# A change to a kernel

A Trainium2 kernel in Tile for eight cores. Each change is traced through the code before it is run; then its result is given, and at the end why.

## The inputs

From the reference program:

~~~python
kernel_name = 'mk_prb_d1_jaxref_r4_d49618'
~~~

The reference program's inputs, by name, type and shape, before any split over the cores:

~~~text
L0_attn_x: bfloat16 [8, 1024, 256]
L0_attn_W_in: bfloat16 [256, 512]
L0_attn_b_in: bfloat16 [512]
L0_attn_conv_w: bfloat16 [256, 1, 4]
L0_attn_conv_b: bfloat16 [256]
L0_attn_W_bc: bfloat16 [256, 32]
L0_attn_b_bc: bfloat16 [32]
L0_attn_W_dt: bfloat16 [256, 256]
L0_attn_b_dt: bfloat16 [256]
L0_attn_A_log: bfloat16 [256, 16]
L0_attn_D: bfloat16 [256]
L0_attn_W_out: bfloat16 [256, 256]
L0_attn_b_out: bfloat16 [256]
L0_attn_ln_g: bfloat16 [256]
L0_attn_ln_b: bfloat16 [256]
L0_ffn_gate_w: bfloat16 [256, 8]
L0_ffn_w1: bfloat16 [8, 256, 512]
L0_ffn_b1: bfloat16 [8, 512]
L0_ffn_ln1_g: bfloat16 [8, 512]
L0_ffn_ln1_b: bfloat16 [8, 512]
L0_ffn_w2: bfloat16 [8, 512, 256]
L0_ffn_b2: bfloat16 [8, 256]
L0_ffn_ln_g: bfloat16 [256]
L0_ffn_ln_b: bfloat16 [256]
~~~

## The kernel

This version passes the check below.

~~~python
from concourse import bass, mybir
from concourse.masks import make_identity
BF = mybir.dt.bfloat16
F32 = mybir.dt.float32
I32 = mybir.dt.int32
U32 = mybir.dt.uint32
ALU = mybir.AluOpType
ACT = mybir.ActivationFunctionType
AX = mybir.AxisListType
ENG = mybir.EngineType
EPS = 1e-5
NT = 8
NS = 23
BATCHES = [list(range(0, 6)), list(range(6, 12)), list(range(12, 18)), list(range(18, 23))]
LOOK = 14
def input_shard_spec():
    e8 = ("core_a", "core_b", "hbm")
    return {"L0_attn_x": (e8, None, None), "L0_ffn_w1": (e8, None, None), "L0_ffn_w2": (e8, None, None)}
def sync_dep(tc, a, b):
    tc.add_manual_dep(a.ins, b.ins.name, mybir.DependencyInfo(mybir.DependencyClass.Sync, mybir.DependencyReason.DATA), reason="dram rows")
def kernel(tc, ins, outs):
    nc = tc.nc
    V, S, G, T = nc.vector, nc.scalar, nc.gpsimd, nc.tensor
    dma = nc.sync.dma_start
    i_ = lambda n: ins["L0_" + n]
    with (
        tc.sbuf_pool(name="const", bufs=1) as cp,
        tc.sbuf_pool(name="work", bufs=1) as wp,
        tc.psum_pool(name="psum", bufs=1) as pp,
        tc.tile_pool(name="dram", bufs=1, space=bass.MemoryType.DRAM) as dp,
        tc.manual_schedule(engines={ENG.Activation, ENG.PE, ENG.DVE, ENG.Pool, ENG.SP}),
    ):
        banks = [pp.tile([128, 512], F32, name=f"bank{i}") for i in range(4)]
        turn = [0]
        def view(b, off, shape, dt):
            n = 1
            for d in shape[1:]:
                n *= d
            cols = n if dt == F32 else n // 2
            a = banks[b][:, off:off + cols]
            if dt != F32:
                a = a.bitcast(dt)
            if len(shape) == 3:
                a = a.rearrange("p (a b) -> p a b", a=shape[1])
            elif len(shape) == 4:
                a = a.rearrange("p (a b c) -> p a b c", a=shape[1], b=shape[2])
            return a
        def pm(shape, dt, name):
            turn[0] += 1
            return view(turn[0] % 4, 0, shape, dt)
        halves = [0]
        def ph2(shape, dt):
            halves[0] += 1
            h = halves[0] % 8
            return view(h // 2, 256 * (h % 2), shape, dt)
        def spin(n):
            for _ in range(n):
                T.matmul(banks[0][:], fill[:, 0:128], fill[:], start=True, stop=True)
        ident = cp.tile([128, 128], BF, name="ident")
        make_identity(nc, ident[:])
        eps_c = cp.tile([128, 1], F32, name="eps_c")
        V.memset(eps_c[:], EPS)
        ones = cp.tile([128, 128], BF, name="ones")
        V.memset(ones[:], 1.0)
        fill = cp.tile([128, 512], BF, name="fill")
        V.memset(fill[:], 0.0)
        spin(13)
        x_sb = cp.tile([128, NT, 256], BF, name="x_sb", tag="x_sb")
        xv = i_("attn_x")[0].rearrange("(k p) d -> p k d", p=128)
        w_in = cp.tile([128, 2, 512], BF, name="w_in")
        a_log = cp.tile([128, 2, 16], BF, name="a_log")
        dma(out=a_log[:], in_=i_("attn_A_log")[:, :].rearrange("(k p) n -> p k n", p=128))
        dma(out=x_sb[:, 0:2, :], in_=xv[:, 0:2, :])
        dma(out=x_sb[:, 2:4, :], in_=xv[:, 2:4, :])
        cw = cp.tile([128, 2, 4], BF, name="cw")
        dma(out=cw[:], in_=i_("attn_conv_w")[:, 0, :].rearrange("(k p) j -> p k j", p=128))
        dma(out=w_in[:], in_=i_("attn_W_in")[:, :].rearrange("(k p) o -> p k o", p=128))
        cv = cp.tile([128, 10], BF, name="cv")
        for nm, a, b in (("attn_b_in", 0, 4), ("attn_conv_b", 4, 6), ("attn_b_dt", 6, 8), ("attn_D", 8, 10)):
            dma(out=cv[:, a:b], in_=i_(nm)[:].rearrange("(k p) -> p k", p=128))
        dma(out=x_sb[:, 4:8, :], in_=xv[:, 4:8, :])
        gate_w = cp.tile([128, 2, 8], BF, name="gate_w")
        dma(out=gate_w[:], in_=i_("ffn_gate_w")[:, :].rearrange("(k p) o -> p k o", p=128))
        w_bc = cp.tile([128, 2, 32], BF, name="w_bc")
        dma(out=w_bc[:], in_=i_("attn_W_bc")[:, :].rearrange("(k p) o -> p k o", p=128))
        w_dt = cp.tile([128, 2, 256], BF, name="w_dt")
        dma(out=w_dt[:], in_=i_("attn_W_dt")[:, :].rearrange("(k p) o -> p k o", p=128))
        wraw = cp.tile([128, 4096], BF, name="wraw", tag="wraw")
        w1o = wraw[:, 0:1024].rearrange("p (k h) -> p k h", k=2)
        pid = nc.sync.partition_id()
        w1first = cp.tile([128, 2, 512], BF, name="w1first")
        G.memset(w1first[:], 0.0)
        dma(out=w1o[:, 0, :], in_=i_("ffn_w1")[0, 1:129, :])
        dma(out=w1o[0:127, 1, :], in_=i_("ffn_w1")[0, 129:256, :])
        dma(out=w1o[127:128, 1, :], in_=i_("ffn_b1")[bass.ds(pid, 1), :])
        dma(out=w1first[:, 0, :], in_=i_("ffn_w1")[0, 0, :].partition_broadcast(128))
        dma(out=w1first[0:127, 1, :], in_=i_("ffn_w1")[0, 0, :].partition_broadcast(127))
        w2o = wraw[:, 1024:2048].rearrange("p (k d) -> p k d", k=4)
        dma(out=w2o, in_=i_("ffn_w2")[0].rearrange("(k p) d -> p k d", p=128))
        b_bcc = cp.tile([16, 1], BF, name="b_bcc")
        dma(out=b_bcc[:], in_=i_("attn_b_bc")[16:32].unsqueeze(1))
        b_bcr = cp.tile([128, 32], BF, name="b_bcr")
        V.memset(b_bcr[:], 0.0)
        dma(out=b_bcr[0:1, :], in_=i_("attn_b_bc")[:].unsqueeze(0))
        gown = cp.tile([128, 512], BF, name="gown")
        dma(out=gown[:], in_=i_("ffn_ln1_g")[bass.ds(pid, 1), :].rearrange("o h -> (o h)").partition_broadcast(128))
        l1col = cp.tile([128, 4], BF, name="l1col")
        dma(out=l1col[:], in_=i_("ffn_ln1_b")[bass.ds(pid, 1), :].rearrange("o (j p) -> p (o j)", p=128))
        zt = cp.tile([128, 256], BF, name="zt")
        V.memset(zt[:], 0.0)
        xs_d = dp.tile([NS * 128, 256], BF, name="xs_d")
        ys_d = dp.tile([NS * 128, 256], BF, name="ys_d")
        dma(out=xs_d[:, :].rearrange("(j p) d -> p j d", p=128), in_=zt[:].unsqueeze(1).to_broadcast([128, NS, 256]))
        b2e = cp.tile([128, 256], BF, name="b2e")
        V.memset(b2e[:], 0.0)
        b_outr = cp.tile([128, 256], BF, name="b_outr")
        V.memset(b_outr[:], 0.0)
        cwf = cp.tile([128, 2, 4], F32, name="cwf")
        G.tensor_copy(cwf[:], cw[:])
        dconv = cp.tile([128, 2, 4, 128], BF, name="dconv")
        for h in range(2):
            for j in range(4):
                G.tensor_scalar(dconv[:, h, j, :], ident[:], cwf[:, h, j:j + 1], None, op0=ALU.mult)
        cvf = cp.tile([128, 10], F32, name="cvf")
        G.tensor_copy(cvf[:], cv[:])
        b_in, conv_b, b_dt, dvec = cvf[:, 0:4], cvf[:, 4:6], cvf[:, 6:8], cvf[:, 8:10]
        b_bccf = cp.tile([16, 1], F32, name="b_bccf")
        G.tensor_copy(b_bccf[:], b_bcc[:])
        xs = cp.tile([128, 2, 1027], BF, name="xs", tag="xs")
        V.memset(xs[:, :, 0:3], 0.0)
        mhalf = cp.tile([128, 8], F32, name="mhalf")
        V.memset(mhalf[:], -0.5)
        lst = cp.tile([128, 128], BF, name="lst")
        iota8 = cp.tile([128, 8], F32, name="iota8")
        iotas = cp.tile([1, NS], F32, name="iotas")
        G.affine_select(out=lst[:], in_=ones[:], compare_op=ALU.is_gt, fill=0.0, base=0, pattern=[[1, 128]], channel_multiplier=-1)
        G.iota(iota8[:], [[1, 8]], base=0, channel_multiplier=0, allow_small_or_imprecise_dtypes=True)
        G.iota(iotas[:], [[1, NS]], base=0, channel_multiplier=0, allow_small_or_imprecise_dtypes=True)
        G.tensor_tensor(w1o, w1o, w1first[:], op=ALU.subtract)
        mv = cp.tile([128, NT, 2], F32, name="mv")
        xn = cp.tile([128, NT, 257], BF, name="xn")
        V.memset(xn[:, :, 256:257], 1.0)
        xnT = cp.tile([128, 2, 1024], BF, name="xnT", tag="xnT")
        rstd0 = cp.tile([128, NT], F32, name="rstd0")
        sts = {}
        def ln_stats(k):
            sts[k] = wp.tile([128, 6], F32, name="st", bufs=4)
            V.bn_stats(sts[k][:], x_sb[:, k, :])
        def ln_aggr(k):
            V.bn_aggr(mv[:, k, :], sts[k][:])
        def ln_sqrt(c):
            S.activation(rstd0[:, c * 4:c * 4 + 4], mv[:, c * 4:c * 4 + 4, 1], ACT.Sqrt, bias=eps_c[:])
        def ln_pow(c):
            r = rstd0[:, c * 4:c * 4 + 4]
            G.tensor_scalar(r, mv[:, c * 4:c * 4 + 4, 1], EPS, None, op0=ALU.add)
            G.tensor_tensor(r, r, mhalf[:, 0:4], op=ALU.pow)
        def ln_apply(c):
            for k in range(c * 4, c * 4 + 4):
                V.tensor_scalar(xn[:, k, 0:256], x_sb[:, k, :], mv[:, k, 0:1], rstd0[:, k:k + 1], op0=ALU.subtract, op1=ALU.mult)
        def x_trans(c, kp, act):
            pt = pm([128, 2, 2, 128], BF, "pt")
            for kk in range(2):
                k = c * 4 + kp * 2 + kk
                for h in range(2):
                    T.transpose(pt[:, h, kk, :], xn[:, k, h * 128:(h + 1) * 128], ident[:])
            k0 = c * 4 + kp * 2
            o, p = xnT[:, :, k0 * 128:(k0 + 2) * 128], pt[:].rearrange("p h k t -> p h (k t)")
            S.activation(o, p, ACT.Identity) if act else V.tensor_copy(o, p)
        CS = [slice(0, 512), slice(512, 1024)]
        gate = cp.tile([128, 2, 1024], BF, name="gate")
        xc = cp.tile([128, 2, 1024], BF, name="xc")
        dt = cp.tile([128, 2, 1024], BF, name="dt")
        u = cp.tile([128, 2, 1024], BF, name="u", tag="u")
        uT = cp.tile([128, NT, 256], BF, name="uT")
        btok = cp.tile([128, NT, 16], F32, name="btok")
        cT = cp.tile([16, 1024], BF, name="cT")
        c_d = dp.tile([16, 1024], BF, name="c_d")
        cbc = {}
        def in_proj(c, o):
            p = pm([128, 512], F32, "pin")
            for k in range(2):
                T.matmul(p[:], w_in[:, k, o * 128:(o + 1) * 128], xnT[:, k, CS[c]], start=k == 0, stop=k == 1)
            return p
        def ssm_in(c, h, act):
            p = in_proj(c, h)
            o = xs[:, h, 3 + c * 512:3 + (c + 1) * 512]
            if act:
                S.activation(o, p[:], ACT.Identity, bias=b_in[:, h:h + 1])
            else:
                V.tensor_scalar(o, p[:], b_in[:, h:h + 1], None, op0=ALU.add)
        def conv(c, h):
            p = pm([128, 512], F32, "pcv")
            for j in range(4):
                T.matmul(p[:], dconv[:, h, j, :], xs[:, h, c * 512 + j:c * 512 + j + 512], start=j == 0, stop=j == 3)
            S.activation(xc[:, h, CS[c]], p[:], ACT.Silu, bias=conv_b[:, h:h + 1])
        def gate_in(c, o):
            p = in_proj(c, 2 + o)
            S.activation(gate[:, o, CS[c]], p[:], ACT.Silu, bias=b_in[:, 2 + o:3 + o])
        def c_proj(c, act):
            sl = CS[c]
            p = pm([128, 512], F32, "pct")
            for k in range(2):
                T.matmul(p[:16, :], w_bc[:, k, 16:32], xc[:, k, sl], start=k == 0, stop=k == 1)
            if act:
                S.activation(cT[:, sl], p[:16, :], ACT.Identity, bias=b_bccf[:, 0:1])
            else:
                V.tensor_scalar(cT[:, sl], p[:16, :], b_bccf[:, 0:1], None, op0=ALU.add)
            dma(out=c_d[:, sl], in_=cT[:, sl])
        def c_bcast(c, q):
            t = wp.tile([128, 4, 512], BF, name="cbc", bufs=4)
            dma(out=t[:], in_=c_d[q * 4:q * 4 + 4, CS[c]].partition_broadcast(128))
            cbc[c, q] = t
        def b_proj(c):
            pb = pm([128, 4, 16], F32, "pb")
            for k in range(4):
                tk = slice(c * 512 + k * 128, c * 512 + (k + 1) * 128)
                for kk in range(2):
                    T.matmul(pb[:, k, :], xc[:, kk, tk], w_bc[:, kk, 0:16], start=kk == 0, stop=False)
                T.matmul(pb[:, k, :], ones[:], b_bcr[:, 0:16], start=False, stop=True)
            late["pb"] = pb
            if c == 0:
                b_evac(0)
        def b_evac(c=1):
            V.tensor_copy(btok[:, c * 4:c * 4 + 4, :], late["pb"][:])
        def dt_proj(c, h):
            sl = CS[c]
            p = pm([128, 512], F32, "pdt")
            for k in range(2):
                T.matmul(p[:], w_dt[:, k, h * 128:(h + 1) * 128], xc[:, k, sl], start=k == 0, stop=k == 1)
            S.activation(dt[:, h, sl], p[:], ACT.Softplus, bias=b_dt[:, h:h + 1])
        def u_mul(c, h):
            V.tensor_tensor(u[:, h, CS[c]], dt[:, h, CS[c]], xc[:, h, CS[c]], op=ALU.mult)
        def u_trans(c, kp, act):
            pt = view(2 + kp, 0, [128, 2, 2, 128], BF)
            for h in range(2):
                for kk in range(2):
                    k = c * 4 + kp * 2 + kk
                    T.transpose(pt[:, kk, h, :], u[:, h, k * 128:(k + 1) * 128], ident[:])
            k0 = c * 4 + kp * 2
            o, p = uT[:, k0:k0 + 2, :], pt[:].rearrange("p k h t -> p k (h t)")
            S.activation(o, p, ACT.Identity) if act else V.tensor_copy(o, p)
        dD = cp.tile([128, 2, 128], BF, name="dD")
        w_out = cp.tile([128, 2, 256], BF, name="w_out")
        def bcast(name, n):
            t = cp.tile([128, n], BF, name="bc_" + name)
            dma(out=t[:], in_=i_(name)[:].partition_broadcast(128))
            return t
        late = {}
        def late_loads():
            dma(out=b2e[:8, :], in_=i_("ffn_b2")[:, :])
            dma(out=w_out[:], in_=i_("attn_W_out")[:, :].rearrange("(k p) o -> p k o", p=128))
            dma(out=b_outr[0:1, :], in_=i_("attn_b_out")[:].unsqueeze(0))
            for n in ("attn_ln_g", "attn_ln_b", "ffn_ln_g", "ffn_ln_b"):
                late[n] = bcast(n, 256)
        def expert_biases():
            b2s = cp.tile([8, 1], F32, name="b2s")
            V.tensor_reduce(b2s[:], b2e[:8], axis=AX.X, op=ALU.add)
            V.tensor_scalar(b2s[:], b2s[:], 1.0 / 256, None, op0=ALU.mult)
            V.tensor_scalar(b2e[:8], b2e[:8], b2s[:], None, op0=ALU.subtract)
        def out_weights():
            wos = cp.tile([128, 2], F32, name="wos")
            V.tensor_reduce(wos[:], w_out[:], axis=AX.X, op=ALU.add)
            V.tensor_scalar(wos[:], wos[:], 1.0 / 256, None, op0=ALU.mult)
            for k in range(2):
                V.tensor_scalar(w_out[:, k, :], w_out[:, k, :], wos[:, k:k + 1], None, op0=ALU.subtract)
        def out_bias():
            bos = cp.tile([1, 1], F32, name="bos")
            V.tensor_reduce(bos[:], b_outr[0:1, :], axis=AX.X, op=ALU.add)
            V.tensor_scalar(bos[:], bos[:], 1.0 / 256, None, op0=ALU.mult)
            V.tensor_scalar(b_outr[0:1, :], b_outr[0:1, :], bos[:, 0:1], None, op0=ALU.subtract)
        xb = x_sb
        def residual():
            beb = cp.tile([128, 256], BF, name="beb")
            V.tensor_tensor(beb[:], late["attn_ln_b"][:], late["ffn_ln_b"][:], op=ALU.add)
            late["beb"] = beb
        def residual_add(q):
            ks = slice(2 * q, 2 * q + 2)
            V.tensor_tensor(xb[:, ks, :], x_sb[:, ks, :], late["beb"][:].unsqueeze(1).to_broadcast([128, 2, 256]), op=ALU.add)
        m8 = cp.tile([128, NT, 8], F32, name="m8")
        ix = cp.tile([128, NT, 8], U32, name="ix")
        ixf = cp.tile([128, NT, 2], F32, name="ixf")
        oh = cp.tile([128, NT * 2, 8], F32, name="oh")
        ohv = oh[:].rearrange("p (k s) e -> p k s e", s=2)
        mask = cp.tile([128, 9, 8], BF, name="mask")
        mf = mask[:].rearrange("p k e -> p (k e)")
        cum = cp.tile([128, 9, 8], F32, name="cum")
        pr = cp.tile([128, NT, 2, 8], F32, name="pr")
        pos = cp.tile([128, NT, 2], U32, name="pos")
        eti = cp.tile([1, NS], I32, name="eti")
        wts = cp.tile([128, NT, 2], F32, name="wts")
        combb = cp.tile([128, NT, 8], BF, name="combb")
        combT = cp.tile([128, NT, 128], BF, name="combT")
        def route_top():
            V.memset(mask[:, 8, :], 0.0)
            for k in range(NT):
                V.max(m8[:, k, :], lg[:, k, :])
            for k in range(NT):
                V.max_index(ix[:, k, :], m8[:, k, :], lg[:, k, :])
        def route_mask():
            V.tensor_copy(ixf[:], ix[:, :, 0:2])
            V.tensor_tensor(oh[:], iota8[:].unsqueeze(1).to_broadcast([128, NT * 2, 8]), ixf[:].rearrange("p k s -> p (k s)").unsqueeze(2).to_broadcast([128, NT * 2, 8]), op=ALU.is_equal)
            V.tensor_tensor(mask[:, 0:8, :], ohv[:, :, 0, :], ohv[:, :, 1, :], op=ALU.add)
        def route_count():
            pc = pm([128, 9, 8], F32, "pc")
            pcf = pc[:].rearrange("p k e -> p (k e)")
            T.matmul(pcf, lst[:], mf, start=True, stop=False, skip_group_check=True)
            for s in range(1, 9):
                T.matmul(pcf[:, s * 8:72], ones[:], mf[:, 0:72 - s * 8], start=False, stop=s == 8, skip_group_check=True)
            V.tensor_copy(cum[:], pc[:])
        def route_pos():
            ti = cp.tile([128, 8], I32, name="ti")
            V.tensor_scalar(ti[:], cum[:, 8, :], 127.0, None, op0=ALU.add)
            V.tensor_scalar(ti[:], ti[:], 7, None, op0=ALU.logical_shift_right)
            tf = cp.tile([128, 8], F32, name="tf")
            V.tensor_copy(tf[:], ti[:])
            one8 = cp.tile([128, 8], F32, name="one8")
            V.memset(one8[:], 1.0)
            tinc = cp.tile([128, 8], F32, name="tinc")
            V.tensor_tensor_scan(tinc[:], one8[:], tf[:], 0.0, op0=ALU.mult, op1=ALU.add)
            base = cp.tile([128, 8], F32, name="base")
            V.tensor_tensor(base[:], tinc[:], tf[:], op=ALU.subtract)
            V.tensor_scalar(base[:], base[:], 128.0, None, op0=ALU.mult)
            V.tensor_tensor(cum[:, 0:8, :], cum[:, 0:8, :], base[:].unsqueeze(1).to_broadcast([128, 8, 8]), op=ALU.add)
            V.tensor_tensor(pr[:], ohv, cum[:, 0:8, :].unsqueeze(2).to_broadcast([128, 8, 2, 8]), op=ALU.mult)
            posf = cp.tile([128, NT, 2], F32, name="posf")
            V.tensor_reduce(posf[:], pr[:], axis=AX.X, op=ALU.add)
            V.tensor_copy(pos[:], posf[:])
            late["tinc"] = tinc
        def route_tiles():
            cmp = cp.tile([1, NS, 8], F32, name="cmp")
            V.tensor_tensor(cmp[:], late["tinc"][0:1, :].unsqueeze(1).to_broadcast([1, NS, 8]), iotas[:].unsqueeze(2).to_broadcast([1, NS, 8]), op=ALU.is_le)
            etf = cp.tile([1, NS], F32, name="etf")
            V.tensor_reduce(etf[:], cmp[:], axis=AX.X, op=ALU.add)
            V.tensor_scalar(eti[:], etf[:], 7.0, None, op0=ALU.min)
        def route_w1():
            V.tensor_tensor(wts[:, :, 1], m8[:, :, 1], m8[:, :, 0], op=ALU.subtract)
            S.activation(wts[:, :, 1], wts[:, :, 1], ACT.Exp)
        def route_w2():
            V.tensor_scalar(wts[:, :, 0], wts[:, :, 1], 1.0, None, op0=ALU.add)
            V.reciprocal(wts[:, :, 0], wts[:, :, 0])
            V.tensor_tensor(wts[:, :, 1], wts[:, :, 1], wts[:, :, 0], op=ALU.mult)
            V.tensor_tensor(pr[:], ohv, wts[:].unsqueeze(3).to_broadcast([128, NT, 2, 8]), op=ALU.mult)
            V.tensor_tensor(combb[:], pr[:, :, 0, :], pr[:, :, 1, :], op=ALU.add)
            V.memset(combT[:], 0.0)
        def route_comb():
            ptc = pm([128, NT, 128], BF, "ptc")
            for k in range(NT):
                T.transpose(ptc[:8, k, :], combb[:, k, :], ident[:])
            S.activation(combT[:8], ptc[:8], ACT.Identity)
        scat = []
        def scatter(k):
            for s in range(2):
                ii = G.indirect_dma_start(out=xs_d[:, :], out_offset=bass.IndirectOffsetOnAxis(ap=pos[:, k, s:s + 1], axis=0), in_=xn[:, k, 1:257], in_offset=None)
                if scat:
                    tc.declare_no_dep(ii.ins, group="scat", reason="rows are distinct")
                tc.add_to_no_dep_group("scat", ii.ins)
                scat.append(ii)
        xg = []
        def load_slots(b):
            tl = BATCHES[b]
            t = cp.tile([128, len(tl), 256], BF, name=f"xg{b}")
            ld = dma(out=t[:], in_=xs_d[tl[0] * 128:(tl[-1] + 1) * 128, :].rearrange("(j p) d -> p j d", p=128))
            for sc in scat:
                sync_dep(tc, ld, sc)
            xg.append(t)
        pay = cp.tile([128, 520 + 2048], BF, name="pay", tag="pay")
        mview = pay[:, 0:512].rearrange("p (k d) -> p k d", k=2)
        w1g = pay[:, 512:1536].rearrange("p (k h) -> p k h", k=2)
        l1f = pay[:, 1536:1544].bitcast(F32)
        w2c = pay[:, 1544:2568].rearrange("p (k d) -> p k d", k=4)
        w1c = wraw[:, 2048:3072].rearrange("p (k h) -> p k h", k=2)
        w1T = wraw[:, 3072:4096].rearrange("p (j d) -> p j d", j=4)
        rs = cp.tile([128, 8], F32, name="rs")
        sqj = wp.tile([128, 512], BF, name="sqj", bufs=1)
        def w1_sums():
            for k in range(2):
                S.activation(sqj[:], w1o[:, k, :], ACT.Identity, scale=-1.0 / 512, accum_out=rs[:, k:k + 1])
        def w2_sums():
            for k in range(4):
                S.activation(sqj[:, 0:256], w2o[:, k, :], ACT.Identity, scale=-1.0 / 256, accum_out=rs[:, 2 + k:3 + k])
        def w1_centre():
            for k in range(2):
                S.activation(w1c[:, k, :], w1o[:, k, :], ACT.Identity, bias=rs[:, k:k + 1])
        def w_fold():
            for k in range(2):
                G.tensor_tensor(w1g[:, k, :], w1c[:, k, :], gown[:], op=ALU.mult)
            G.tensor_copy(l1f, l1col[:])
        def w2_fold():
            for k in range(4):
                G.tensor_scalar(w2c[:, k, :], w2o[:, k, :], rs[:, 2 + k:3 + k], None, op0=ALU.add)
        def m_trans():
            pt = pm([128, 4, 256], BF, "pwt")
            for j in range(4):
                for k in range(2):
                    T.transpose(pt[:, j, k * 128:(k + 1) * 128], w1c[:, k, j * 128:(j + 1) * 128], ident[:])
            S.activation(w1T, pt[:], ACT.Identity)
        def m_mul():
            for k in range(2):
                p = pm([128, 256], F32, "pM")
                for j in range(4):
                    T.matmul(p[:], w1T[:, j, k * 128:(k + 1) * 128], w1T[:, j, :], start=j == 0, stop=j == 3)
                S.activation(mview[:, k, 0:256], p[:], ACT.Identity, scale=1.0 / 512)
        pg_ = {}
        def gating():
            pg = pm([128, NT, 8], F32, "pg")
            for k in range(NT):
                for kk in range(2):
                    T.matmul(pg[:, k, :], xnT[:, kk, k * 128:(k + 1) * 128], gate_w[:, kk, :], start=kk == 0, stop=kk == 1)
            pg_[0] = pg
        lg = cp.tile([128, NT, 8], F32, name="lg")
        aneg = cp.tile([128, 2, 16], F32, name="aneg")
        junk = cp.tile([128, 1], F32, name="junk")
        S.activation(aneg[:], a_log[:], ACT.Exp)
        for k in range(4):
            ln_stats(k)
        for k in range(4):
            ln_aggr(k)
        ln_sqrt(0)
        V.tensor_scalar(aneg[:], aneg[:], -1.0, None, op0=ALU.mult)
        ln_stats(4)
        V.reciprocal(rstd0[:, 0:4], rstd0[:, 0:4])
        ln_apply(0)
        x_trans(0, 0, False)
        x_trans(0, 1, True)
        for k in range(5, 8):
            ln_stats(k)
        for k in range(4, 8):
            ln_aggr(k)
        ln_sqrt(1)
        S.activation(junk[:], eps_c[:], ACT.Silu)
        spin(2)
        ssm_in(0, 0, False)
        ssm_in(0, 1, True)
        spin(1)
        V.reciprocal(rstd0[:, 4:8], rstd0[:, 4:8])
        ln_apply(1)
        conv(0, 0)
        conv(0, 1)
        x_trans(1, 0, False)
        x_trans(1, 1, False)
        gating()
        V.tensor_copy(lg[:], pg_[0][:])
        route_top()
        route_mask()
        dt_proj(0, 0)
        dt_proj(0, 1)
        c_proj(0, False)
        c_bcast(0, 0)
        b_proj(0)
        u_mul(0, 0)
        u_mul(0, 1)
        u_trans(0, 0, False)
        u_trans(0, 1, False)
        WC = ((0, 512), (512, 1544), (1544, 2568))
        walls = [dp.tile([8, 128, b - a], BF, name=f"wall{q}") for q, (a, b) in enumerate(WC)]
        gather = tc.collective(replica_groups=[list(range(8))], shared_outs=[w[:] for w in walls], sems=3)
        def w_gather(q, cc):
            cc.remote_dma_broadcast_einops(walls[q][:], pay[:, WC[q][0]:WC[q][1]], remote_sem=cc.sems[q], repeat="R p f -> S R p f")
            cc.wait_inc(cc.sems[q], 16, acquire=[walls[q][:]])
        state = {}
        def st_l1(i):
            e = nc.sync.value_load(eti[0:1, i:i + 1], min_val=0, max_val=7)
            t = wp.tile([128, 512], BF, name="wm", bufs=6)
            dma(out=t[:], in_=walls[0][bass.ds(e, 1), :, :].rearrange("o p f -> p (o f)"))
            state["e", i], state["wm", i] = e, t
        def st_l2(i):
            e = state["e", i]
            t = wp.tile([128, 2056], BF, name="wgt", bufs=4)
            dma(out=t[:, 0:1032], in_=walls[1][bass.ds(e, 1), :, :].rearrange("o p f -> p (o f)"))
            dma(out=t[:, 1032:2056], in_=walls[2][bass.ds(e, 1), :, :].rearrange("o p f -> p (o f)"))
            state["wg", i] = t
        def st_a1(i):
            b, j = i // 6, i % 6
            if j == 0:
                state["ss", b] = wp.tile([128, 6], F32, name="ss", bufs=2)
            x = xg[b][:, j, :]
            pt = view(1, 384, [128, 2, 128], BF)
            for k in range(2):
                T.transpose(pt[:, k, :], x[:, k * 128:(k + 1) * 128], ident[:])
            xt = wp.tile([128, 2, 128], BF, name="xt", bufs=3)
            if A1[i] <= 18 or 31 <= A1[i] <= 37:
                V.tensor_copy(xt[:], pt[:])
            else:
                S.activation(xt[:], pt[:], ACT.Identity)
            state["xt", i] = xt
        def st_a2(i):
            b, j = i // 6, i % 6
            wm, xt = state["wm", i], state["xt", i]
            ph = view(0, 0, [128, 256], F32)
            for k in range(2):
                T.matmul(ph[:], xt[:, k, :], wm[:, k * 256:k * 256 + 256], start=k == 0, stop=k == 1)
            state["ph", i] = ph
        def st_a3(i):
            b, j = i // 6, i % 6
            ph = state["ph", i]
            sq = wp.tile([128, 256], BF, name="sq", bufs=1)
            V.scalar_tensor_tensor(sq[:], ph[:], 1.0, xg[b][:, j, :], op0=ALU.mult, op1=ALU.mult, accum_out=state["ss", b][:, j:j + 1])
        def st_r(b, q):
            lo, hi = 3 * q, min(3 * q + 3, len(BATCHES[b]))
            if q == 0:
                state["t", b] = wp.tile([128, 6], F32, name="mt", bufs=2)
                state["r", b] = wp.tile([128, 6], F32, name="mr", bufs=2)
            t, r = state["t", b], state["r", b]
            G.tensor_scalar(t[:, lo:hi], state["ss", b][:, lo:hi], EPS, None, op0=ALU.add)
            G.tensor_tensor(r[:, lo:hi], t[:, lo:hi], mhalf[:, lo:hi], op=ALU.pow)
        def st_dg(i):
            b, j = i // 6, i % 6
            dg = wp.tile([128, 128], BF, name="dg", bufs=3)
            V.tensor_scalar(dg[:], ident[:], state["r", b][:, j:j + 1], None, op0=ALU.mult)
            state["dg", i] = dg
        def st_b(i):
            b, j = i // 6, i % 6
            dg = state["dg", i]
            x = xg[b][:, j, :]
            px = view(1, 0, [128, 2, 128], F32)
            for k in range(2):
                T.matmul(px[:, k, :], x[:, k * 128:(k + 1) * 128], dg[:], start=True, stop=True)
            xst = wp.tile([128, 2, 128], BF, name="xst", bufs=6)
            if 31 <= C1[i] <= 37:
                V.tensor_copy(xst[:], px[:])
            else:
                S.activation(xst[:], px[:], ACT.Identity)
            state["xst", i] = xst
        def st_c1(i):
            wg, xst = state["wg", i], state["xst", i]
            pt = view(2 + i % 2, 0, [128, 4, 128], F32)
            for j in range(4):
                for k in range(2):
                    T.matmul(pt[:, j, :], wg[:, k * 512 + j * 128:k * 512 + (j + 1) * 128], xst[:, k, :], start=k == 0, stop=k == 1)
            gl = wp.tile([128, 4, 128], BF, name="gl", bufs=2)
            lb = wg[:, 1024:1032].bitcast(F32)
            for j in range(4):
                S.activation(gl[:, j, :], pt[:, j, :], ACT.Gelu, bias=lb[:, j:j + 1])
            state["gl", i] = gl
        def st_c2(i):
            wg, gl = state["wg", i], state["gl", i]
            py_ = view(2 + i % 2, 0, [128, 256], F32)
            for j in range(4):
                T.matmul(py_[:], gl[:, j, :], wg[:, 1032 + j * 256:1032 + (j + 1) * 256], start=j == 0, stop=j == 3)
            state["py", i] = py_
        def st_c3(i):
            ye = wp.tile([128, 256], BF, name="ye", bufs=3)
            S.activation(ye[:], state["py", i][:], ACT.Identity)
            state["ye", i] = ye
        def st_c4(i):
            dma(out=ys_d[i * 128:(i + 1) * 128, :], in_=state["ye", i][:])
        ob = cp.tile([128, NT, 256], BF, name="ob", tag="pay")
        def pair():
            return pm([128, 2, 256], F32, "pn")
        def squares(p):
            ss = wp.tile([128, 2], F32, name="ssn", bufs=3)
            for kk in range(2):
                sq = wp.tile([128, 256], BF, name="sqn", bufs=2)
                S.activation(sq[:], p[:, kk, :], ACT.Square, scale=1.0 / 16, accum_out=ss[:, kk:kk + 1])
            return ss
        def rstd_pool(key):
            t = wp.tile([128, 2], F32, name="tn", bufs=3)
            r = wp.tile([128, 2], F32, name="rn", bufs=3)
            G.tensor_scalar(t[:], state["ss", key][:], EPS, None, op0=ALU.add)
            G.tensor_tensor(r[:], t[:], mhalf[:, 0:2], op=ALU.pow)
            state["rn", key] = r
        def rstd_act(key):
            t = wp.tile([128, 2], F32, name="tn", bufs=3)
            S.activation(t[:], state["ss", key][:], ACT.Sqrt, bias=eps_c[:])
            V.reciprocal(t[:], t[:])
            state["rn", key] = t
        def fin(key, gb, out):
            kp = key[1]
            p, r = state["pn", key], state["rn", key]
            o = wp.tile([128, 2, 256], BF, name="o", bufs=2)
            for kk in range(2):
                V.scalar_tensor_tensor(o[:, kk, :], p[:, kk, :], r[:, kk:kk + 1], late[gb][:], op0=ALU.mult, op1=ALU.mult)
            ks = slice(2 * kp, 2 * kp + 2)
            V.tensor_tensor(out[:, ks, :], xb[:, ks, :], o[:], op=ALU.add)
        def moe_get(k):
            yg_ = []
            for s in range(2):
                t = wp.tile([128, 256], BF, name="yge", bufs=8)
                G.indirect_dma_start(out=t[:], out_offset=None, in_=ys_d[:, :], in_offset=bass.IndirectOffsetOnAxis(ap=pos[:, k, s:s + 1], axis=0))
                yg_.append(t)
            state["yg", k] = yg_
        def moe_dg(k):
            for s in range(2):
                dg = wp.tile([128, 128], BF, name="dgw", bufs=6)
                S.activation(dg[:], ident[:], ACT.Identity, scale=wts[:, k, s:s + 1])
                state["dgw", k, s] = dg
        def moe_mm(kp):
            p = pair()
            T.matmul(p[:], ident[:], xn[:, 2 * kp:2 * kp + 2, 0:256], start=True, stop=False, skip_group_check=True)
            for kk in range(2):
                k = 2 * kp + kk
                T.matmul(p[:, kk, :], combT[:, k, :], b2e[:], start=False, stop=False, skip_group_check=True)
                for s in range(2):
                    T.matmul(p[:, kk, :], state["dgw", k, s][:], state["yg", k][s][:], start=False, stop=s == 1, skip_group_check=True)
            state["pn", ("mo", kp)] = p
            state["ss", ("mo", kp)] = squares(p)
        def mam_mm(kp, part=None):
            if part != 1:
                p = pair()
                state["pn", ("ma", kp)] = p
                T.matmul(p[:], ident[:], xn[:, 2 * kp:2 * kp + 2, 0:256], start=True, stop=False, skip_group_check=True)
                T.matmul(p[:], ones[:], b_outr[:].unsqueeze(1).to_broadcast([128, 2, 256]), start=False, stop=False, skip_group_check=True)
            else:
                p = state["pn", ("ma", kp)]
            for kk in range(2):
                k = 2 * kp + kk
                tk = slice(k * 128, (k + 1) * 128)
                if part != 1:
                    T.matmul(p[:, kk, :], yg[:, 0, tk], w_out[:, 0, :], start=False, stop=False, skip_group_check=True)
                if part != 0:
                    T.matmul(p[:, kk, :], yg[:, 1, tk], w_out[:, 1, :], start=False, stop=True, skip_group_check=True)
            if part != 0:
                state["ss", ("ma", kp)] = squares(p)
        steps = [(c, h, n) for c in range(2) for n in range(16) for h in range(2)]
        hend = cp.tile([128, 2, 16], F32, name="hend")
        yg = cp.tile([128, 2, 1024], BF, name="yg", tag="xnT")
        bd, dAs, pys, pbs, hss, hcs = {}, {}, {}, {}, {}, {}
        plan = {}
        def at(j, f, *a):
            plan.setdefault(j, []).append((f, a))
        def do_exp(j):
            c, h, n = steps[j]
            dA = wp.tile([128, 512], BF, name="dA", bufs=LOOK + 2)
            S.activation(dA[:], dt[:, h, CS[c]], ACT.Exp, scale=aneg[:, h, n:n + 1])
            dAs[j] = dA
        def do_bd(c, n):
            t = wp.tile([128, 4, 128], BF, name="bdiag", bufs=5)
            G.affine_select(out=t[:], in_=btok[:, c * 4:c * 4 + 4, n:n + 1].to_broadcast([128, 4, 128]), compare_op=ALU.is_equal, fill=0.0, base=0, pattern=[[0, 4], [-1, 128]], channel_multiplier=1)
            bd[c, n] = t
        def do_b(j):
            c, h, n = steps[j]
            p = pp.tile([128, 512], F32, name="bps", bufs=2)
            for k in range(4):
                T.matmul(p[:, k * 128:(k + 1) * 128], uT[:, c * 4 + k, h * 128:(h + 1) * 128], bd[c, n][:, k, :], start=True, stop=True)
            pbs[j] = p
        def do_scan(j):
            c, h, n = steps[j]
            hs = wp.tile([128, 512], BF, name="hs", bufs=6)
            V.tensor_tensor_scan(hs[:], dAs[j][:], pbs[j][:], 0.0 if c == 0 else hend[:, h, n:n + 1], op0=ALU.mult, op1=ALU.add)
            hss[j] = hs
        def do_c(j):
            c, h, n = steps[j]
            hc = wp.tile([128, 512], BF, name="hc", bufs=4)
            eng = V if j in DVEC else G
            eng.tensor_tensor(hc[:], hss[j][:], cbc[c, n // 4][:, n % 4, :], op=ALU.mult)
            hcs[j] = hc
            if c == 0:
                G.tensor_copy(hend[:, h, n:n + 1], hss[j][:, 511:512])
        def do_y(j):
            c, h, n = steps[j]
            if n == 0:
                pys[c, h] = pp.tile([128, 512], F32, name="y", bufs=2)
                T.matmul(pys[c, h][:], dD[:, h, :], xc[:, h, CS[c]], start=True, stop=False)
            py = pys[c, h]
            T.matmul(py[:], ident[:], hcs[j][:], start=False, stop=n == 15)
            if n == 15:
                w = 512 if (c, h) != (1, 1) else 256
                for q in range(0, 512, w):
                    t0 = c * 512 + q
                    V.tensor_tensor(yg[:, h, t0:t0 + w], py[:, q:q + w], gate[:, h, t0:t0 + w], op=ALU.mult)
        DVEC = set(range(0, 11)) | set(range(49, 64))
        at(0, lambda: open_gather())
        at(0, w1_sums)
        at(0, w1_centre)
        at(0, w_fold)
        at(0, lambda: w_gather(1, opened["g"]))
        at(0, route_count)
        at(0, route_pos)
        at(1, w2_sums)
        at(11, w2_fold)
        at(3, m_trans)
        at(5, m_mul)
        at(3, late_loads)
        for k in range(8):
            at((3 * k) // 2, scatter, k)
        at(10, lambda: [load_slots(b) for b in range(4)])
        at(4, route_tiles)
        at(2, c_bcast, 0, 1)
        at(4, c_bcast, 0, 2)
        at(5, c_bcast, 0, 3)
        at(4, ssm_in, 1, 0, True)
        at(5, ssm_in, 1, 1, True)
        at(6, conv, 1, 0)
        at(6, conv, 1, 1)
        at(7, c_proj, 1, True)
        at(7, gate_in, 0, 0)
        at(7, gate_in, 0, 1)
        at(8, gate_in, 1, 0)
        at(8, gate_in, 1, 1)
        at(8, b_proj, 1)
        at(8, dt_proj, 1, 0)
        at(8, dt_proj, 1, 1)
        at(9, b_evac)
        at(12, u_mul, 1, 0)
        at(13, u_mul, 1, 1)
        at(14, u_trans, 1, 0, False)
        at(15, u_trans, 1, 1, False)
        at(11, expert_biases)
        at(21, out_weights)
        at(22, out_bias)
        at(23, residual)
        for q in range(4):
            at(24 + q, residual_add, q)
        at(34, route_w1)
        at(39, route_w2)
        at(49, route_comb)
        for q in range(4):
            at((18, 22, 30, 38)[q], c_bcast, 1, q)
        WIN = {5, 6, 7, 8} | set(range(19, 31)) | set(range(37, 48))
        A1 = [13 + i for i in range(12)] + [29 + i for i in range(11)]
        C1 = [19 + i for i in range(12)] + [37 + i for i in range(11)]
        for i in range(NS):
            at(10 if i < 6 else A1[i] - 3, st_l1, i)
            at(C1[i] - 2, st_l2, i)
            at(A1[i], st_a1, i)
            at(A1[i] + 1, st_a2, i)
            at(A1[i] + 2, st_a3, i)
            at(C1[i] - 1, st_dg, i)
            at(C1[i] - 1, st_b, i)
            at(C1[i], st_c1, i)
            at(C1[i] + 1, st_c2, i)
            at(C1[i] + 1, st_c3, i)
            at(C1[i] + 2, st_c4, i)
            b, j = i // 6, i % 6
            if j % 3 == 2 or i == NS - 1:
                at(A1[i] + 2, st_r, b, j // 3)
        early = [st_dg]
        order = [st_l1, st_b, st_c2, st_c3, st_a1, st_c1, st_a3, st_a2, st_r, st_l2, st_c4, 0]
        ga, fa = "attn_ln_g", "ffn_ln_g"
        for kp in range(2):
            at(49 + kp, mam_mm, kp)
            at(50 + kp, rstd_pool, ("ma", kp))
            at(51 + kp, fin, ("ma", kp), ga, xb)
        for k in range(NT):
            at(50 + (3 * k) // 2, moe_get, k)
            at(52 + (3 * k) // 2, moe_dg, k)
        for kp in range(4):
            a = 53 + 3 * kp
            at(a, moe_mm, kp)
            at(a + 1, rstd_pool if kp < 1 else rstd_act, ("mo", kp))
            at(a + 2, fin, ("mo", kp), fa, ob if kp < 2 else xb)
        at(68, mam_mm, 2, 0)
        at(68, mam_mm, 3, 0)
        for n in range(2):
            do_bd(0, n)
        def d_diag():
            for h in range(2):
                G.tensor_scalar(dD[:, h, :], ident[:], dvec[:, h:h + 1], None, op0=ALU.mult)
        at(0, d_diag)
        opened = {}
        def open_gather():
            opened["g"] = gather.__enter__()
        def close_gather():
            gather.__exit__(None, None, None)
        at(13, lambda: w_gather(2, opened["g"]))
        at(6, lambda: w_gather(0, opened["g"]))
        at(13, close_gather)
        every = []
        def open_send():
            every.extend(cp.tile([128, 8, 512], BF, name=f"every{q}", tag="wraw" if q == 0 else f"every{q}") for q in range(4))
            opened["s"] = tc.collective(replica_groups=[list(range(8))], shared_outs=[t[:] for t in every], sems=4)
            opened["f"] = opened["s"].__enter__()
        def send(q):
            opened["f"].remote_dma_broadcast_einops(every[q][:], ob[:, 2 * q:2 * q + 2, :].rearrange("p k d -> p (k d)"), remote_sem=opened["f"].sems[q], repeat="R p f -> S p R f")
            opened["f"].wait_inc(opened["f"].sems[q], 16, acquire=[every[q][:]])
            for k in range(2):
                t0 = (2 * q + k) * 128
                dma(out=outs[0][:, t0:t0 + 128, :].rearrange("r p d -> p r d"), in_=every[q][:, :, k * 256:(k + 1) * 256])
        at(50, open_send)
        at(56, send, 0)
        at(59, send, 1)
        ne = 0
        while ne < 3:
            do_exp(ne)
            ne += 1
        do_b(0)
        for j in range(64 + 6):
            todo = sorted(plan.get(j, ()), key=lambda fa: order.index(fa[0]) if fa[0] in order else 11)
            for f, a in todo:
                if f in early:
                    f(*a)
            if j + 1 < 64:
                do_b(j + 1)
            if j < 64:
                do_scan(j)
            if 2 <= j < 66:
                do_c(j - 2)
            nb = j // 2 + 2
            if j % 2 == 0 and nb < 32:
                do_bd(nb // 16, nb % 16)
            if 4 <= j < 68:
                do_y(j - 4)
            if j < 48:
                for f, a in todo:
                    if f not in early:
                        f(*a)
            lim = 0
            while j < 64 and ne < 64 and (ne <= j + 2 or (ne < j + LOOK and lim < (2 if j < 10 else 4 if 30 < j < 50 else 3) and j not in WIN)):
                do_exp(ne)
                ne += 1
                lim += 1
            if j >= 48:
                for f, a in todo:
                    if f not in early:
                        f(*a)
        for j in range(64 + 6, 80):
            for f, a in plan.get(j, ()):
                f(*a)
        for kp in (2, 3):
            mam_mm(kp, 1)
            rstd_act(("ma", kp))
        for kp in (2, 3):
            fin(("ma", kp), ga, ob)
            send(kp)
        opened["s"].__exit__(None, None, None)
~~~

## The check

Each version is built for the chip and then run in the instruction-level simulator with its race detector on. The run must end, and the outputs must be finite and agree with the reference within bounds. A version can fail by a data race, a semaphore race, a deadlock, NaN or inf, wrong values, a read of memory that it has not written, or a refusal by the build. The simulator fills memory that was never written with NaN and refuses most reads of bytes that still belong to an earlier tile. Tile gives a tile its slot at its first write; tiles of one tag take their slots in the order in which the code first writes them, while other ready work may be reordered; a deadlock over slots is found when the kernel is built.

## Change 1, to the kernel above

~~~diff
--- before.py
+++ after.py
@@ -72,13 +72,13 @@
         dma(out=a_log[:], in_=i_("attn_A_log")[:, :].rearrange("(k p) n -> p k n", p=128))
         dma(out=x_sb[:, 0:2, :], in_=xv[:, 0:2, :])
         dma(out=x_sb[:, 2:4, :], in_=xv[:, 2:4, :])
+        dma(out=x_sb[:, 4:8, :], in_=xv[:, 4:8, :])
         cw = cp.tile([128, 2, 4], BF, name="cw")
         dma(out=cw[:], in_=i_("attn_conv_w")[:, 0, :].rearrange("(k p) j -> p k j", p=128))
         dma(out=w_in[:], in_=i_("attn_W_in")[:, :].rearrange("(k p) o -> p k o", p=128))
         cv = cp.tile([128, 10], BF, name="cv")
         for nm, a, b in (("attn_b_in", 0, 4), ("attn_conv_b", 4, 6), ("attn_b_dt", 6, 8), ("attn_D", 8, 10)):
             dma(out=cv[:, a:b], in_=i_(nm)[:].rearrange("(k p) -> p k", p=128))
-        dma(out=x_sb[:, 4:8, :], in_=xv[:, 4:8, :])
         gate_w = cp.tile([128, 2, 8], BF, name="gate_w")
         dma(out=gate_w[:], in_=i_("ffn_gate_w")[:, :].rearrange("(k p) o -> p k o", p=128))
         w_bc = cp.tile([128, 2, 32], BF, name="w_bc")
@@ -123,9 +123,8 @@
                 G.tensor_scalar(dconv[:, h, j, :], ident[:], cwf[:, h, j:j + 1], None, op0=ALU.mult)
         cvf = cp.tile([128, 10], F32, name="cvf")
         G.tensor_copy(cvf[:], cv[:])
+        G.tensor_tensor(w1o, w1o, w1first[:], op=ALU.subtract)
         b_in, conv_b, b_dt, dvec = cvf[:, 0:4], cvf[:, 4:6], cvf[:, 6:8], cvf[:, 8:10]
-        b_bccf = cp.tile([16, 1], F32, name="b_bccf")
-        G.tensor_copy(b_bccf[:], b_bcc[:])
         xs = cp.tile([128, 2, 1027], BF, name="xs", tag="xs")
         V.memset(xs[:, :, 0:3], 0.0)
         mhalf = cp.tile([128, 8], F32, name="mhalf")
@@ -136,7 +135,11 @@
         G.affine_select(out=lst[:], in_=ones[:], compare_op=ALU.is_gt, fill=0.0, base=0, pattern=[[1, 128]], channel_multiplier=-1)
         G.iota(iota8[:], [[1, 8]], base=0, channel_multiplier=0, allow_small_or_imprecise_dtypes=True)
         G.iota(iotas[:], [[1, NS]], base=0, channel_multiplier=0, allow_small_or_imprecise_dtypes=True)
-        G.tensor_tensor(w1o, w1o, w1first[:], op=ALU.subtract)
+        dD = cp.tile([128, 2, 128], BF, name="dD")
+        for h in range(2):
+            G.tensor_scalar(dD[:, h, :], ident[:], dvec[:, h:h + 1], None, op0=ALU.mult)
+        b_bccf = cp.tile([16, 1], F32, name="b_bccf")
+        G.tensor_copy(b_bccf[:], b_bcc[:])
         mv = cp.tile([128, NT, 2], F32, name="mv")
         xn = cp.tile([128, NT, 257], BF, name="xn")
         V.memset(xn[:, :, 256:257], 1.0)
@@ -239,7 +242,6 @@
             k0 = c * 4 + kp * 2
             o, p = uT[:, k0:k0 + 2, :], pt[:].rearrange("p k h t -> p k (h t)")
             S.activation(o, p, ACT.Identity) if act else V.tensor_copy(o, p)
-        dD = cp.tile([128, 2, 128], BF, name="dD")
         w_out = cp.tile([128, 2, 256], BF, name="w_out")
         def bcast(name, n):
             t = cp.tile([128, n], BF, name="bc_" + name)
@@ -307,7 +309,7 @@
             for s in range(1, 9):
                 T.matmul(pcf[:, s * 8:72], ones[:], mf[:, 0:72 - s * 8], start=False, stop=s == 8, skip_group_check=True)
             V.tensor_copy(cum[:], pc[:])
-        def route_pos():
+        def route_base():
             ti = cp.tile([128, 8], I32, name="ti")
             V.tensor_scalar(ti[:], cum[:, 8, :], 127.0, None, op0=ALU.add)
             V.tensor_scalar(ti[:], ti[:], 7, None, op0=ALU.logical_shift_right)
@@ -320,12 +322,14 @@
             base = cp.tile([128, 8], F32, name="base")
             V.tensor_tensor(base[:], tinc[:], tf[:], op=ALU.subtract)
             V.tensor_scalar(base[:], base[:], 128.0, None, op0=ALU.mult)
+            late["tinc"], late["base"] = tinc, base
+        def route_pos():
+            base = late["base"]
             V.tensor_tensor(cum[:, 0:8, :], cum[:, 0:8, :], base[:].unsqueeze(1).to_broadcast([128, 8, 8]), op=ALU.add)
             V.tensor_tensor(pr[:], ohv, cum[:, 0:8, :].unsqueeze(2).to_broadcast([128, 8, 2, 8]), op=ALU.mult)
             posf = cp.tile([128, NT, 2], F32, name="posf")
             V.tensor_reduce(posf[:], pr[:], axis=AX.X, op=ALU.add)
             V.tensor_copy(pos[:], posf[:])
-            late["tinc"] = tinc
         def route_tiles():
             cmp = cp.tile([1, NS, 8], F32, name="cmp")
             V.tensor_tensor(cmp[:], late["tinc"][0:1, :].unsqueeze(1).to_broadcast([1, NS, 8]), iotas[:].unsqueeze(2).to_broadcast([1, NS, 8]), op=ALU.is_le)
@@ -368,26 +372,25 @@
         w1g = pay[:, 512:1536].rearrange("p (k h) -> p k h", k=2)
         l1f = pay[:, 1536:1544].bitcast(F32)
         w2c = pay[:, 1544:2568].rearrange("p (k d) -> p k d", k=4)
-        w1c = wraw[:, 2048:3072].rearrange("p (k h) -> p k h", k=2)
-        w1T = wraw[:, 3072:4096].rearrange("p (j d) -> p j d", j=4)
+        w1c = wraw[:, 3072:4096].rearrange("p (k h) -> p k h", k=2)
+        w1T = wraw[:, 2048:3072].rearrange("p (j d) -> p j d", j=4)
         rs = cp.tile([128, 8], F32, name="rs")
         sqj = wp.tile([128, 512], BF, name="sqj", bufs=1)
-        def w1_sums():
-            for k in range(2):
-                S.activation(sqj[:], w1o[:, k, :], ACT.Identity, scale=-1.0 / 512, accum_out=rs[:, k:k + 1])
+        def w1_centre():
+            V.tensor_reduce(rs[:, 0:2], w1o, axis=AX.X, op=ALU.add)
+            V.tensor_scalar(rs[:, 0:2], rs[:, 0:2], 1.0 / 512, None, op0=ALU.mult)
+            for k in range(2):
+                V.tensor_scalar(w1c[:, k, :], w1o[:, k, :], rs[:, k:k + 1], None, op0=ALU.subtract)
         def w2_sums():
             for k in range(4):
                 S.activation(sqj[:, 0:256], w2o[:, k, :], ACT.Identity, scale=-1.0 / 256, accum_out=rs[:, 2 + k:3 + k])
-        def w1_centre():
-            for k in range(2):
-                S.activation(w1c[:, k, :], w1o[:, k, :], ACT.Identity, bias=rs[:, k:k + 1])
         def w_fold():
             for k in range(2):
                 G.tensor_tensor(w1g[:, k, :], w1c[:, k, :], gown[:], op=ALU.mult)
             G.tensor_copy(l1f, l1col[:])
         def w2_fold():
             for k in range(4):
-                G.tensor_scalar(w2c[:, k, :], w2o[:, k, :], rs[:, 2 + k:3 + k], None, op0=ALU.add)
+                V.tensor_scalar(w2c[:, k, :], w2o[:, k, :], rs[:, 2 + k:3 + k], None, op0=ALU.add)
         def m_trans():
             pt = pm([128, 4, 256], BF, "pwt")
             for j in range(4):
@@ -417,23 +420,23 @@
             ln_aggr(k)
         ln_sqrt(0)
         V.tensor_scalar(aneg[:], aneg[:], -1.0, None, op0=ALU.mult)
-        ln_stats(4)
         V.reciprocal(rstd0[:, 0:4], rstd0[:, 0:4])
         ln_apply(0)
         x_trans(0, 0, False)
         x_trans(0, 1, True)
-        for k in range(5, 8):
+        for k in range(4, 8):
             ln_stats(k)
         for k in range(4, 8):
             ln_aggr(k)
         ln_sqrt(1)
-        S.activation(junk[:], eps_c[:], ACT.Silu)
         spin(2)
         ssm_in(0, 0, False)
         ssm_in(0, 1, True)
+        S.activation(junk[:], eps_c[:], ACT.Silu)
         spin(1)
         V.reciprocal(rstd0[:, 4:8], rstd0[:, 4:8])
         ln_apply(1)
+        w1_centre()
         conv(0, 0)
         conv(0, 1)
         x_trans(1, 0, False)
@@ -447,10 +450,13 @@
         c_proj(0, False)
         c_bcast(0, 0)
         b_proj(0)
+        route_count()
+        route_base()
         u_mul(0, 0)
         u_mul(0, 1)
         u_trans(0, 0, False)
         u_trans(0, 1, False)
+        route_pos()
         WC = ((0, 512), (512, 1544), (1544, 2568))
         walls = [dp.tile([8, 128, b - a], BF, name=f"wall{q}") for q, (a, b) in enumerate(WC)]
         gather = tc.collective(replica_groups=[list(range(8))], shared_outs=[w[:] for w in walls], sems=3)
@@ -660,19 +666,15 @@
                     V.tensor_tensor(yg[:, h, t0:t0 + w], py[:, q:q + w], gate[:, h, t0:t0 + w], op=ALU.mult)
         DVEC = set(range(0, 11)) | set(range(49, 64))
         at(0, lambda: open_gather())
-        at(0, w1_sums)
-        at(0, w1_centre)
         at(0, w_fold)
         at(0, lambda: w_gather(1, opened["g"]))
-        at(0, route_count)
-        at(0, route_pos)
         at(1, w2_sums)
-        at(11, w2_fold)
-        at(3, m_trans)
-        at(5, m_mul)
+        at(14, w2_fold)
+        at(1, m_trans)
+        at(2, m_mul)
         at(3, late_loads)
         for k in range(8):
-            at((3 * k) // 2, scatter, k)
+            at((4 * k) // 3, scatter, k)
         at(10, lambda: [load_slots(b) for b in range(4)])
         at(4, route_tiles)
         at(2, c_bcast, 0, 1)
@@ -690,7 +692,7 @@
         at(8, b_proj, 1)
         at(8, dt_proj, 1, 0)
         at(8, dt_proj, 1, 1)
-        at(9, b_evac)
+        at(11, b_evac)
         at(12, u_mul, 1, 0)
         at(13, u_mul, 1, 1)
         at(14, u_trans, 1, 0, False)
@@ -724,7 +726,7 @@
             b, j = i // 6, i % 6
             if j % 3 == 2 or i == NS - 1:
                 at(A1[i] + 2, st_r, b, j // 3)
-        early = [st_dg]
+        early = [st_a3, st_dg]
         order = [st_l1, st_b, st_c2, st_c3, st_a1, st_c1, st_a3, st_a2, st_r, st_l2, st_c4, 0]
         ga, fa = "attn_ln_g", "ffn_ln_g"
         for kp in range(2):
@@ -743,18 +745,14 @@
         at(68, mam_mm, 3, 0)
         for n in range(2):
             do_bd(0, n)
-        def d_diag():
-            for h in range(2):
-                G.tensor_scalar(dD[:, h, :], ident[:], dvec[:, h:h + 1], None, op0=ALU.mult)
-        at(0, d_diag)
         opened = {}
         def open_gather():
             opened["g"] = gather.__enter__()
         def close_gather():
             gather.__exit__(None, None, None)
-        at(13, lambda: w_gather(2, opened["g"]))
-        at(6, lambda: w_gather(0, opened["g"]))
-        at(13, close_gather)
+        at(14, lambda: w_gather(2, opened["g"]))
+        at(4, lambda: w_gather(0, opened["g"]))
+        at(14, close_gather)
         every = []
         def open_send():
             every.extend(cp.tile([128, 8, 512], BF, name=f"every{q}", tag="wraw" if q == 0 else f"every{q}") for q in range(4))
~~~

### Trace

1. The hunks in order:
   - The load of `x_sb[:, 4:8, :]` moves ahead of `cw`, on the sync queue.
   - `G.tensor_tensor(w1o, w1o, w1first[:], ...)` moves up behind `cvf`, and `b_bccf` moves down.
   - `dD` and its two `G.tensor_scalar` calls move from the loop's step 0 into setup.
   - `route_pos` splits into `route_base` and `route_pos`, passing `late["base"]`.
   - `w1c` and `w1T` swap columns in `wraw`.
   - `w1_sums` goes, and `w1_centre` becomes four Vector instructions on `rs[:, 0:2]` and `w1c`.
   - `w2_fold` moves from Pool to Vector.
   - `ln_stats(4)` and the junk Silu move.
   - `w1_centre`, `route_count`, `route_base` and `route_pos` run before the main loop.
   - New steps: `w2_fold` 11 to 14, `m_trans` 3 to 1, `m_mul` 5 to 2, scatter `(4*k)//3`, `b_evac` 9 to 11.
   - `st_a3` becomes early.
   - Gather 2 and the close move to 14, gather 0 to 4.

2. Setup moves. `w1o` is written by three DMAs and `w1first` by a memset and two DMAs, all issued above the new place of the subtract. Row 127 of `w1first[:, 1]` stays zero from the memset, so the bias row is untouched as before. `dvec` is assigned one line after the subtract and read below it by the `dD` lines. `cvf` is filled by then, and `dD` is a full `[128, 2, 128]`. `b_bccf` is first read in `c_proj(0, False)`, called far below. All these names exist before use.

3. Does the earlier subtract stall Pool for ever? It waits on loads on the sync queue. The sync entries ahead of them are plain loads into fresh tiles. The `xs_d` fill comes after them and needs only `zt`, a Vector memset. No entry there needs a later Pool instruction, so the stall ends.

4. Layer norm statistics. Tag `st` has 4 slots: k=0..3 take them, `ln_aggr(0..3)` reads them, and k=4..7 follow. The fifth first write waits on `ln_aggr(0)`, which stands earlier on Vector. `rstd0[:, 0:4]` is still inverted before `ln_apply(0)`, and 4:8 after `ln_sqrt(1)`. The junk Silu writes only `junk`.

5. `w1_centre`. `V.tensor_reduce(rs[:, 0:2], w1o, axis=AX.X, ...)` takes `[128, 2, 512]` bf16 in SBUF to `[128, 2]` fp32, a free-axis reduce, which the Trainium skill's VectorE page allows. Is the sign still right? The old code added -sum/512 as a bias; the new code scales the sum by 1/512 and subtracts it. The values agree. The dependent scalar reads on the same engine need a semaphore by that page, which the drain does not replace; these are ordinary tile accesses, for which the framework creates the waits. `rs[:, 2:6]` is written only by `w2_sums`, so the columns stay apart.

6. The swap in `wraw`. `w1o` has 0:1024, `w2o` 1024:2048, `w1T` 2048:3072, `w1c` 3072:4096: disjoint, ending at 4096. `w1c` is complete before the loop; `w_fold` reads it at step 0 and `m_trans` at step 1. `w1T` is written at 1 and read by `m_mul` at 2. `every[0]` shares the tag `wraw`, and it is created and listed in `shared_outs` in `open_send` at 50. The last `wraw` read is `w2_fold` at 14, so the slot is free.

7. Routing. `route_mask` precedes `route_count`, and `mask[:, 8]` is zeroed in `route_top`. `lst` and `ones` are set up. The count group starts with `start=True` over all 72 columns, then adds s=1..8, and is evacuated at once into `cum`. `route_base` reads `cum[:, 8, :]` and stores `tinc` and `base` in `late`, which exists before the call. `route_pos` fetches `base`; its update of `cum` follows. `route_tiles` at 4 finds `tinc`. `pr` is rewritten only in `route_w2` at 39.

8. Do shifted `pm` turns let a bank be overwritten before its reader? Nearly every `pm` view is evacuated inside its function. `gating` is copied directly after its call. `b_proj(0)` evacuates itself before `route_count`. The case left is `b_proj(1)` at 8 with `b_evac` at 11. Let its turn be t: `dt_proj(1,0)` takes t+1 and `dt_proj(1,1)` takes t+2, both other banks mod 4. Steps 9 and 10 hold no `pm` call. In the loop, fixed views start with `st_a1` at 13. At 11 the bank still holds `pb`. The first `btok[:, 4:8]` reader is `do_bd(16)` at j=28. The suspicion fails.

9. `pm` calls total the same before step 49, so the late pairs sit in the same banks as earlier. `u_trans(1, 0)` at 14 uses bank 2 and `u_trans(1, 1)` at 15 bank 3, while `st_c1` begins at 19.

10. `st_a3` early. For i=0: `st_a1` at 13, `st_a2` at 14 into bank 0, `st_a3` at the start of 15, before `st_a2(1)` writes bank 0 later in 15. Middle, i=12: 29, 30, 31. Last, i=22: 39, 40, 41. `state["ph", i]` and `state["ss", b]` always exist. `st_r(0, 0)` at 17 runs late in the step, after `st_a3(2)`. `st_dg(0)` is at 18. `st_r(0, 1)` at 20 precedes `st_dg(3)` at 21. Both orders hold.

11. Scatter steps for k=0..7 are 0, 1, 2, 4, 5, 6, 8, 9. `load_slots` at 10 therefore sees all 16 entries in `scat` and adds its dependency to each. `pos` is complete before the loop.

12. Gathers. Gather 1 at 0 sends `pay[:, 512:1544]`, written by `w_fold` just before in the list. Gather 0 at 4 sends `mview`, written by `m_mul` at 2; its readers start with `st_l1` at 10. Gather 2 at 14 comes after `w2_fold` in the same list, since both sort to 11 and the sort is stable. `w2_fold` reads `rs[:, 2:6]` from step 1; its column `rs[:, 2+k]` is an SBUF scalar, legal on Vector. The close follows gather 2. `st_l2(0)` at 17 reads `walls[2]` after that wait. Could moving the gathers tie cores together? Every core issues 1, 0, 2 in one order, each after its own producers, and no producer waits on a later gather. Each index of `cc.sems` is still used once.

13. Space: no tile is added; `dD` and `base` only change place in the code.

14. Forecast: the riskiest new access is the delayed `b_evac` read of a rotating bank. It is closed by `at(8, dt_proj, 1, 1)` being the last `pm` user before 11. Next is `walls[0]` gathered at 4, closed by `at(2, m_mul)`. No fault was found, so the version should pass.

Verdict before the run: it passes the check (chance of passing: 91 in 100).

### Result

The version passed the check.

## Why change 1 passed

A near version read memory that it had not written, or went out of bounds:

~~~text
concourse.bass_interp.WorkerFailure: Worker process crashed during simulation: 1 (exit code 1), 2 (exit code 1), 3 (exit code 1), 4 (exit code 1), 5 (exit code 1), 6 (exit code 1), 8 (exit code 1)
Worker 1 raised RuntimeError: Attempt to read data for sbuf tensor pay_240 (id: 61) accessed memory that's uninitialized
(The other workers' errors are in this exception's `raised`, and on stderr.)
~~~

From that version to this one:

~~~diff
--- before.py
+++ after.py
@@ -751,7 +751,7 @@
         def close_gather():
             gather.__exit__(None, None, None)
-        at(13, lambda: w_gather(2, opened["g"]))
+        at(14, lambda: w_gather(2, opened["g"]))
         at(4, lambda: w_gather(0, opened["g"]))
-        at(13, close_gather)
+        at(14, close_gather)
         every = []
         def open_send():
~~~

The place most easily broken is the third send from `pay`. `w_gather(2, ...)` reads `pay[:, 1544:2568]`, the columns of `w2c`, and only `w2_fold` writes them. The change moves that writer from step 11 to 14 with `at(14, w2_fold)`. What keeps the send right is `at(14, lambda: w_gather(2, opened["g"]))`. Neither function stands in `order`, so both sort to key 11. `sorted` is stable and `w2_fold` is entered first, so the fold is issued before the send.

The near version differs only in `at(13, lambda: w_gather(2, opened["g"]))` and `at(13, close_gather)`. Its send is traced one step before the fold. Tile orders a read only after writes traced earlier, so nothing could hold that send back. The message names the tensor, "sbuf tensor pay_240", and says that the read met memory that is "uninitialized"; it gives no columns, but the only read of `pay` that the differing lines move is gather 2's, of 1544:2568.

The other two sends follow their writers: `w_fold` is entered before gather 1 at step 0, and `m_mul` at 2 precedes gather 0 at 4. The message confirms that the send must be issued after the fold; that the stable order of the plan does this within step 14 is read from the code, and the pass agrees with it.

On a chip. No chip run of this version is shown, and a pass in the simulator leaves that open.

The trace in hindsight. Step 12 decided it: it placed `w2_fold` before gather 2 in the same list and gave the sort as the reason. The near version's run shows that the send must follow the fold; it does not test the sort within one step, which rests on the code and on the pass. Step 14 ranked the delayed `b_evac` as the riskiest access and did not name gather 2, though that is where one step of difference fails. 

Recounting confirms scatter steps 0, 1, 2, 4, 5, 6, 8, 9; `st_a3` at 15, 31 and 41; and `dt_proj` as the last `pm` user before step 11. The pass settles, for the simulator, the doubts about the bank that waits for `b_evac`, the swapped `wraw` columns and the early `st_a3`. No step leaned on left-out lines.

To carry over. When the writer of a send's source slice moves to a later step of a scheduled plan, check that the send is still issued after it, and within one step check the sort key and the order in which the entries were added.
